# A change to a kernel

A Trainium2 kernel in raw Bass for eight cores. Each change is traced through the code before it is run; then its result is given, and at the end why.

## The inputs

From the reference program:

~~~python
kernel_name = 'mk_sandwich_d1_jaxref_2048_734a41'
def setup_inputs(seed: int = 0):
    np.random.seed(seed)
    _w = jnp.asarray
    def _L0_attn_setup():
        import jax, jax.numpy as jnp
        import numpy as np
        B, S, D, H = (2, 2048, 2048, 16)
        HD = D // H
        key = jax.random.key(seed)
        ks = jax.random.split(key, 5)
        scale = 0.02
        return {'hidden_states': jax.random.normal(ks[0], (B, S, D), dtype=jnp.float32), 'Wqkv_w': jax.random.normal(ks[1], (3 * D, D), dtype=jnp.float32) * scale, 'Wqkv_b': jax.random.normal(ks[2], (3 * D,), dtype=jnp.float32) * scale, 'out_w': jax.random.normal(ks[3], (D, D), dtype=jnp.float32) * scale, 'out_b': jax.random.normal(ks[4], (D,), dtype=jnp.float32) * scale}
    _L0_attn_in = _L0_attn_setup()
    def _L0_ffn_setup():
        import jax, jax.numpy as jnp
        import numpy as np
        LHS_BITS = 8
        RHS_BITS = 8
        def fake_quant(x, bits, axes):
            qmax = 2.0 ** (bits - 1) - 1.0
            amax = jnp.max(jnp.abs(x), axis=axes, keepdims=True)
            scale = jnp.where(amax > 0, amax / qmax, jnp.ones_like(amax))
            q = jnp.clip(jnp.round(x / scale), -qmax, qmax) * scale
            return x + jax.lax.stop_gradient(q - x)
        key = jax.random.key(seed)
        k1, k2, k3 = jax.random.split(key, 3)
        B, S, D, F = (4, 2048, 2048, 2048)
        x = jax.random.normal(k1, (B, S, D), dtype=jnp.float32)
        kernel = jax.random.normal(k2, (D, F), dtype=jnp.float32) * (1.0 / np.sqrt(D))
        bias = jax.random.normal(k3, (F,), dtype=jnp.float32) * 0.02
        return {'x': x, 'kernel': kernel, 'bias': bias}
    _L0_ffn_in = _L0_ffn_setup()
    _d = {
        "L0_attn_hidden_states": _L0_attn_in["hidden_states"],
        "L0_attn_Wqkv_w": _L0_attn_in["Wqkv_w"],
        "L0_attn_Wqkv_b": _L0_attn_in["Wqkv_b"],
        "L0_attn_out_w": _L0_attn_in["out_w"],
        "L0_attn_out_b": _L0_attn_in["out_b"],
        "L0_ffn_kernel": _L0_ffn_in["kernel"],
        "L0_ffn_bias": _L0_ffn_in["bias"],
    }
    _x0 = _d["L0_attn_hidden_states"]
    _d["L0_attn_hidden_states"] = jax.random.normal(jax.random.fold_in(jax.random.key(seed), 1), (4, 4096, 2048), dtype=_x0.dtype)
    del _x0
    return _d
~~~

## The kernel

This version passes the check below.

~~~python
import numpy as np
from contextlib import ExitStack
import concourse.bass as bass
import concourse.mybir as mybir
from concourse.bass_utils import run_bass_kernel_spmd
F32 = mybir.dt.float32
BF16 = mybir.dt.bfloat16
I32 = mybir.dt.int32
AF = mybir.ActivationFunctionType
OP = mybir.AluOpType
AX = mybir.AxisListType.X
B, S, D, H, HD = 4, 4096, 2048, 16, 128
TA, TO = 4096, 2048
DC = 16
SMS = 0.08838834764831845
NCORE = 8
def v_group(t, vg):
    if vg >= 2:
        return 256 + 32 * (vg - 2) + t
    if t >= 16:
        return 224 + 16 * vg + t - 16
    return 4 * vg + t if t < 4 else 2 * t + vg
def v_count(n):
    return n if n < 32 else n - 192
Q0, K0 = 32, 96
G_CHUNKS = [3, 3, 3, 3, 2, 3, 3, 3, 3, 3, 3]
G_FIRST = [sum(G_CHUNKS[:g]) for g in range(11)]
NG = 11
DEN_G = 4
NT = 64
HEADROOM = 60.0
ROUND = 12582912.0
def build_program():
    nc = bass.Bass("TRN2", target_bir_lowering=False)
    x_in = nc.dram_tensor("x", [TA, D], F32, kind="ExternalInput").ap()
    wqk = nc.dram_tensor("wqk", [128, 32 * 2048], F32, kind="ExternalInput").ap()
    wv_d = nc.dram_tensor("wv", [128, 4 * 8192], F32, kind="ExternalInput").ap()
    wo_d = nc.dram_tensor("wo", [128, 16 * 2048], F32, kind="ExternalInput").ap()
    kern_d = nc.dram_tensor("kern", [128, 16 * 2048], F32, kind="ExternalInput").ap()
    kernT_d = nc.dram_tensor("kernT", [128, 16 * 2048], F32, kind="ExternalInput").ap()
    bqkv_d = nc.dram_tensor("bqkv", [128, 48], F32, kind="ExternalInput").ap()
    bvrow_d = nc.dram_tensor("bvrow", [1, 2048], F32, kind="ExternalInput").ap()
    obrow_d = nc.dram_tensor("obrow", [1, 2048], F32, kind="ExternalInput").ap()
    fbrow_d = nc.dram_tensor("fbrow", [1, 2048], F32, kind="ExternalInput").ap()
    out_d = nc.dram_tensor("out", [TO, D], F32, kind="ExternalOutput").ap()
    khh = nc.dram_tensor("khh", [H, 128, TA], BF16, kind="Internal").ap()
    vhh = nc.dram_tensor("vhh", [32, 128, 2048], BF16, kind="Internal").ap()
    qhh = nc.dram_tensor("qhh", [H, 128, TO], BF16, kind="Internal").ap()
    ctxh = nc.dram_tensor("ctxh", [H, 128, TO], BF16, kind="Internal").ap()
    sksh = nc.dram_tensor("sksh", [2048], F32, kind="Internal").ap()
    skrh = nc.dram_tensor("skrh", [2048], F32, kind="Internal").ap()
    nqh = nc.dram_tensor("nqh", [H, TO], BF16, kind="Internal").ap()
    mkh = nc.dram_tensor("mkh", [4, 32], F32, kind="Internal").ap()
    nch = nc.dram_tensor("nch", [H, TO], BF16, kind="Internal").ap()
    bqh = nc.dram_tensor("bqh", [1, 2048], BF16, kind="Internal").ap()
    ctx = ExitStack()
    E = ctx.enter_context
    def sem(name):
        return E(nc.semaphore(name))
    def pair(name):
        return [sem(name + "0"), sem(name + "1")]
    stage_end = sem("stage_end")
    bias_ld, fb_ld = sem("bias_ld"), sem("fb_ld")
    kt_ld, kt_max = pair("kt_ld"), sem("kt_max")
    skale_ok, skale_st = sem("skale_ok"), sem("skale_st")
    const_ok, fbias_ok, fbias_st = sem("const_ok"), sem("fbias_ok"), sem("fbias_st")
    x_ld = pair("x_ld")
    ln1_v, ln1_s, ident_ok = sem("ln1_v"), sem("ln1_s"), sem("ident_ok")
    h1t_mm, h1t_ev = sem("h1t_mm"), sem("h1t_ev")
    w_ld = pair("w_ld")
    wv0_ld = [sem("wv0_ld%d" % i) for i in range(4)]
    wv_ld = [None, sem("wv1_ld"), sem("wv2_ld"), sem("wv3_ld")]
    bv_ld = sem("bv_ld")
    proj_mm, proj_ev = sem("proj_mm"), sem("proj_ev")
    qk_st = [sem("qk_st%d" % i) for i in range(4)]
    v_st = pair("v_st")
    sq_ok, nrm_mm, nrm_ev = sem("sq_ok"), sem("nrm_mm"), sem("nrm_ev")
    nq_st, kmax_ok, mk_st, bnd_ld = pair("nq_st"), sem("kmax_ok"), sem("mk_st"), sem("bnd_ld")
    bnd_v, bnd_s, shift_ok, shift_st = sem("bnd_v"), sem("bnd_s"), sem("shift_ok"), sem("shift_st")
    sk_ld = sem("sk_ld")
    k_ld, v_ld, q_ld = pair("k_ld"), pair("v_ld"), pair("q_ld")
    kern_ld, kern_q = sem("kern_ld"), sem("kern_q")
    s_mm, p_exp, pv_mm, ctx_ev = sem("s_mm"), sem("p_exp"), sem("pv_mm"), sem("ctx_ev")
    acc_ok, den_ok, den_mm, den_ev = sem("acc_ok"), sem("den_ok"), sem("den_mm"), sem("den_ev")
    ctx_st = [sem("ctx_st%d" % i) for i in range(4)]
    wo_ld = [sem("wo_ld%d" % i) for i in range(4)]
    ob_ld, bq_ld, ct_ld = sem("ob_ld"), sem("bq_ld"), pair("ct_ld")
    xr_ld = [sem("xr_ld%d" % i) for i in range(4)]
    out_mm, ffn_mm, xqt_mm, xqt_ev = sem("out_mm"), sem("ffn_mm"), sem("xqt_mm"), sem("xqt_ev")
    var_ok, rstd_ok, nm_ok, t_ok = sem("var_ok"), sem("rstd_ok"), sem("nm_ok"), sem("t_ok")
    m3_ok, c_ok, inv_ok, cs_ok, q_ok = sem("m3_ok"), sem("c_ok"), sem("inv_ok"), sem("cs_ok"), sem("q_ok")
    z_ev, zs_ok, zr_ok, ab_ok, u_ok = sem("z_ev"), sem("zs_ok"), sem("zr_ok"), sem("ab_ok"), sem("u_ok")
    out_ok, out_st = sem("out_ok"), pair("out_st")
    ones_f = E(nc.sbuf_tensor("ones_f", [1, 128], F32))
    ones_rbf = E(nc.sbuf_tensor("ones_rbf", [1, 128], BF16))
    epsv = E(nc.sbuf_tensor("epsv", [128, 1], F32))
    bqkv = E(nc.sbuf_tensor("bqkv_sb", [128, 48], F32))
    smal = E(nc.sbuf_tensor("smal", [128, 16], F32))
    sm1 = E(nc.sbuf_tensor("sm1", [1, 16], F32))
    skT = E(nc.sbuf_tensor("skT", [128, 16], F32))
    skpT = E(nc.sbuf_tensor("skpT", [128, 16], F32))
    skrT = E(nc.sbuf_tensor("skrT", [128, 16], F32))
    onesm = E(nc.sbuf_tensor("onesm", [128, 128], BF16))
    ident = E(nc.sbuf_tensor("ident", [128, 128], BF16))
    st1 = ExitStack()
    A1 = st1.enter_context
    h1fm = A1(nc.sbuf_tensor("h1fm", [128, 16 * 4096], BF16))
    wvb = [A1(nc.sbuf_tensor("wvb0", [128, 8192], BF16)), A1(nc.sbuf_tensor("wvb1", [128, 8192], BF16))]
    wfc = [A1(nc.sbuf_tensor("wfc0", [128, 2048], BF16)), A1(nc.sbuf_tensor("wfc1", [128, 2048], BF16))]
    bvB = A1(nc.sbuf_tensor("bvB", [128, 2048], BF16))
    qk = [A1(nc.sbuf_tensor("qk%d" % i, [128, 512], BF16)) for i in range(4)]
    sq = [A1(nc.sbuf_tensor("sq%d" % i, [128, 512], BF16)) for i in range(4)]
    vst = [A1(nc.sbuf_tensor("vst0", [128, 512], BF16)), A1(nc.sbuf_tensor("vst1", [128, 512], BF16))]
    nqrow = [A1(nc.sbuf_tensor("nqrow0", [128, 512], BF16)), A1(nc.sbuf_tensor("nqrow1", [128, 512], BF16))]
    nk2 = A1(nc.sbuf_tensor("nk2", [128, 32], F32))
    bn1 = A1(nc.sbuf_tensor("bn1", [128, 24], F32))
    mv1 = [A1(nc.sbuf_tensor("mv10", [128, 2], F32)), A1(nc.sbuf_tensor("mv11", [128, 2], F32))]
    nm1 = [A1(nc.sbuf_tensor("nm10", [128, 1], F32)), A1(nc.sbuf_tensor("nm11", [128, 1], F32))]
    rs1 = [A1(nc.sbuf_tensor("rs10", [128, 2], F32)), A1(nc.sbuf_tensor("rs11", [128, 2], F32))]
    st1x = ExitStack()
    xst = [st1x.enter_context(nc.sbuf_tensor("xst0", [128, 2048], F32)),
           st1x.enter_context(nc.sbuf_tensor("xst1", [128, 2048], F32))]
    h1t = st1x.enter_context(nc.sbuf_tensor("h1t", [128, 2048], BF16))
    st1x.close()
    ktst = [A1(nc.sbuf_tensor("ktst0", [128, 2048], F32)), A1(nc.sbuf_tensor("ktst1", [128, 2048], F32))]
    fb_row, bq_row = ktst[0][0:1, :], ktst[1][0:1, 0:1024].bitcast(BF16)
    kmax = A1(nc.sbuf_tensor("kmax", [128, 9], F32))
    bndq = A1(nc.sbuf_tensor("bndq", [128, 256], BF16))
    bnd = A1(nc.sbuf_tensor("bnd", [128, 256], F32))
    shift = A1(nc.sbuf_tensor("shift", [128, 256], BF16))
    st1.close()
    ps3 = ExitStack()
    psS = [ps3.enter_context(nc.psum_tensor("psS0", [128, 1536], F32)),
           ps3.enter_context(nc.psum_tensor("psS1", [128, 1536], F32))]
    psO = [ps3.enter_context(nc.psum_tensor("psO0", [128, 512], F32)),
           ps3.enter_context(nc.psum_tensor("psO1", [128, 512], F32))]
    ps3.close()
    ps1 = ExitStack()
    psT = ps1.enter_context(nc.psum_tensor("psT", [128, 2048], BF16))
    psN = [ps1.enter_context(nc.psum_tensor("psN0", [128, 512], F32)),
           ps1.enter_context(nc.psum_tensor("psN1", [128, 512], F32))]
    ps1.close()
    psY = E(nc.psum_tensor("psY", [128, 2048], F32))
    ps4 = ExitStack()
    psQ = ps4.enter_context(nc.psum_tensor("psQ", [128, 2048], BF16))
    ps4.close()
    psF = E(nc.psum_tensor("psF", [128, 2048], F32))
    psB = [psF[:, k * 512:(k + 1) * 512] for k in range(4)]
    st3a = ExitStack()
    kq = st3a.enter_context(nc.sbuf_tensor("kq", [128, 16 * 2048], BF16))
    wob3 = st3a.enter_context(nc.sbuf_tensor("wob3", [128, 8192], BF16))
    ctxt0 = st3a.enter_context(nc.sbuf_tensor("ctxt0", [128, 2048], BF16))
    st3 = ExitStack()
    A3 = st3.enter_context
    Kh = [A3(nc.sbuf_tensor("Kh0", [128, 4096], BF16))]
    Vh = [A3(nc.sbuf_tensor("Vh0", [128, 4096], BF16))]
    Qh = [A3(nc.sbuf_tensor("Qh0", [128, 2048], BF16))]
    negc = [A3(nc.sbuf_tensor("negc0", [128, 2048], BF16))]
    SKb = A3(nc.sbuf_tensor("SKb", [128, 2048], F32))
    RSKb = A3(nc.sbuf_tensor("RSKb", [128, 2048], F32))
    kst = A3(nc.sbuf_tensor("kst0", [128, 2048], F32))
    Kh.append(A3(nc.sbuf_tensor("Kh1", [128, 4096], BF16)))
    Vh.append(A3(nc.sbuf_tensor("Vh1", [128, 4096], BF16)))
    Qh.append(A3(nc.sbuf_tensor("Qh1", [128, 2048], BF16)))
    negc.append(A3(nc.sbuf_tensor("negc1", [128, 2048], BF16)))
    P = [A3(nc.sbuf_tensor("P%d" % i, [128, 3072 if i < 5 else 1536], BF16)) for i in range(6)]
    acc = A3(nc.sbuf_tensor("acc", [128, 3072], BF16))
    acc2 = A3(nc.sbuf_tensor("acc2", [128, 1536], BF16))
    acc3 = A3(nc.sbuf_tensor("acc3", [128, 512], BF16))
    accb = A3(nc.sbuf_tensor("accb", [128, 512], BF16))
    ctxst = [A3(nc.sbuf_tensor("ctxst0", [128, 512], BF16)), A3(nc.sbuf_tensor("ctxst1", [128, 512], BF16))]
    rden = A3(nc.sbuf_tensor("rden", [128, 512], F32))
    st3.close()
    st4 = ExitStack()
    A4 = st4.enter_context
    wob = [A4(nc.sbuf_tensor("wob%d" % i, [128, 8192], BF16)) for i in range(3)] + [wob3]
    ctxt = [ctxt0, A4(nc.sbuf_tensor("ctxt1", [128, 2048], BF16))]
    xt = [A4(nc.sbuf_tensor("xt%d" % i, [128, 2048], BF16)) for i in range(4)]
    xc = A4(nc.sbuf_tensor("xc", [128, 2048], F32))
    xq = A4(nc.sbuf_tensor("xq", [128, 2048], BF16))
    xqT = A4(nc.sbuf_tensor("xqT", [128, 2048], BF16))
    zt = [A4(nc.sbuf_tensor("zt0", [128, 2048], F32)), A4(nc.sbuf_tensor("zt1", [128, 2048], F32))]
    zq = A4(nc.sbuf_tensor("zq", [128, 2048], BF16))
    bqB = A4(nc.sbuf_tensor("bqB", [128, 2048], BF16))
    obr = A4(nc.sbuf_tensor("obr", [128, 512], BF16))
    bnO = A4(nc.sbuf_tensor("bnO", [128, 24], F32))
    bnX = A4(nc.sbuf_tensor("bnX", [128, 24], F32))
    bnZ = A4(nc.sbuf_tensor("bnZ", [128, 24], F32))
    mvO = A4(nc.sbuf_tensor("mvO", [128, 2], F32))
    mvX = A4(nc.sbuf_tensor("mvX", [128, 2], F32))
    mvZ = A4(nc.sbuf_tensor("mvZ", [128, 2], F32))
    var2 = A4(nc.sbuf_tensor("var2", [128, 2], F32))
    rstd2 = A4(nc.sbuf_tensor("rstd2", [128, 2], F32))
    nm = A4(nc.sbuf_tensor("nm", [128, 1], F32))
    m3 = A4(nc.sbuf_tensor("m3", [128, 1], F32))
    r3 = A4(nc.sbuf_tensor("r3", [128, 2], F32))
    amax = A4(nc.sbuf_tensor("amax", [128, 2], F32))
    sx = [A4(nc.sbuf_tensor("sx0", [128, 1], F32)), A4(nc.sbuf_tensor("sx1", [128, 1], F32))]
    zmax = A4(nc.sbuf_tensor("zmax", [128, 8], F32))
    za = A4(nc.sbuf_tensor("za", [128, 1], F32))
    zb = A4(nc.sbuf_tensor("zb", [128, 1], F32))
    st4.close()
    st3a.close()
    def sync_program(e):
        def load_ctx(i):
            e.dma_start(ctxt[i % 2][:].rearrange("p (h t) -> p h t", h=H),
                        ctxh[:, :, i * 128:(i + 1) * 128].transpose([1, 0, 2])).then_inc(ct_ld[i % 2], 16)
        def store_out(j):
            e.wait_ge(out_ok, j + 1)
            e.dma_start(out_d[j * 128:(j + 1) * 128, :], zt[j % 2][:]).then_inc(out_st[j % 2], 16)
        def load_x(i):
            if i >= 2:
                e.wait_ge(ln1_s, i - 1)
            e.dma_start(xst[i % 2][:], x_in[i * 128:(i + 1) * 128, :]).then_inc(x_ld[i % 2], 16)
        def store_v(t, vg):
            m = v_count(v_group(t, vg))
            e.wait_ge(proj_ev, v_group(t, vg) + 1)
            e.dma_start(vhh[t][:, vg * 512:(vg + 1) * 512], vst[m % 2][:]).then_inc(v_st[m % 2], 16)
        def store_norms(head):
            e.wait_ge(nrm_ev, head + 1)
            e.dma_start(nqh[head:head + 1, :].rearrange("o (r f) -> (o r) f", r=4),
                        nqrow[head % 2][0:128:32, :]).then_inc(nq_st[head % 2], 16)
        load_x(0)
        load_x(1)
        e.dma_start(bqkv[:], bqkv_d[:]).then_inc(bias_ld, 16)
        for k in range(4):
            e.wait_ge(wv0_ld[k], 16)
        load_x(2)
        load_x(3)
        e.wait_ge(wv_ld[1], 16)
        load_x(4)
        for t in range(4):
            store_v(t, 0)
        load_x(5)
        for t in range(4):
            store_v(t, 1)
        for t in range(4, 16):
            if t + 2 < 16:
                load_x(t + 2)
            store_v(t, 0)
            store_v(t, 1)
        load_x(16)
        load_x(17)
        for fc in range(16):
            for tt in range(4):
                n = Q0 + 4 * fc + tt
                e.wait_ge(proj_ev, n + 1)
                e.dma_start(qhh[fc, :, tt * 512:(tt + 1) * 512], qk[n % 4][:]).then_inc(qk_st[n % 4], 16)
            if fc + 18 < 32:
                load_x(fc + 18)
            if fc >= 1:
                store_norms(fc - 1)
        for fc in range(16):
            if fc == 0:
                e.wait_ge(ln1_s, 32)
            if fc >= 2:
                e.wait_ge(kt_max, fc - 1)
            e.dma_start(ktst[fc % 2][:], kernT_d[:, fc * 2048:(fc + 1) * 2048]).then_inc(kt_ld[fc % 2], 16)
            for tt in range(8):
                n = K0 + 8 * fc + tt
                e.wait_ge(proj_ev, n + 1)
                e.dma_start(khh[fc, :, tt * 512:(tt + 1) * 512], qk[n % 4][:]).then_inc(qk_st[n % 4], 16)
            if fc == 0:
                store_norms(15)
        e.wait_ge(kt_max, 16)
        e.dma_start(fb_row, fbrow_d[:]).then_inc(fb_ld, 16)
        e.wait_ge(skale_ok, 1)
        e.dma_start(sksh.rearrange("(c p) -> p c", p=128), skpT[:],
                    allow_slow_non_contiguous=True).then_inc(skale_st, 16)
        e.dma_start(skrh.rearrange("(c p) -> p c", p=128), skrT[:],
                    allow_slow_non_contiguous=True).then_inc(skale_st, 16)
        e.wait_ge(kmax_ok, 1)
        e.dma_start(mkh[:], nk2[0:128:32, :]).then_inc(mk_st, 16)
        e.wait_ge(nq_st[0], 128)
        e.wait_ge(nq_st[1], 128)
        e.dma_start(bndq[:], nqh.rearrange("h (b f) -> (h b) f", b=8)).then_inc(bnd_ld, 16)
        e.wait_ge(mk_st, 16)
        for head in range(H):
            e.dma_start(kmax[head * 8:(head + 1) * 8, 0:8].rearrange("p (r c) -> p r c", r=4),
                        mkh[:, 2 * head:2 * head + 2].partition_broadcast(8),
                        allow_slow_non_contiguous=True).then_inc(bnd_ld, 16)
        for t in range(16, 32):
            store_v(t, 0)
        e.wait_ge(fbias_ok, 1)
        e.dma_start(bqh[:], bq_row).then_inc(fbias_st, 16)
        e.wait_ge(shift_ok, 1)
        e.dma_start(nch.rearrange("h (b f) -> (h b) f", b=8), shift[:]).then_inc(shift_st, 16)
        for t in range(16, 32):
            store_v(t, 1)
        for vg in (2, 3):
            for t in range(32):
                store_v(t, vg)
        for k in range(4):
            e.wait_ge(qk_st[k], 16 * 48)
        e.wait_ge(v_st[0], 16 * 64)
        e.wait_ge(v_st[1], 16 * 64)
        e.wait_ge(skale_st, 32)
        e.wait_ge(fbias_st, 16)
        e.wait_ge(shift_st, 16)
        e.drain().then_inc(stage_end, 1)
        e.wait_ge(stage_end, 5)
        def load_head(h):
            p = h % 2
            if h >= 2:
                e.wait_ge(pv_mm, 4 * NG * (h - 1))
            e.dma_start(Kh[p][:], khh[h][:, :]).then_inc(k_ld[p], 16)
            e.dma_start(Vh[p][:], vhh[:, :, h * 128:(h + 1) * 128].transpose([1, 0, 2])).then_inc(v_ld[p], 16)
            e.dma_start(Qh[p][:], qhh[h][:, :]).then_inc(q_ld[p], 16)
            e.dma_start(negc[p][0:96:32, :], nch[h:h + 1, :].broadcast_to([3, TO])).then_inc(q_ld[p], 16)
        load_head(0)
        e.dma_start(SKb[:], sksh.rearrange("(o f) -> o f", o=1).broadcast_to([128, 2048])).then_inc(sk_ld, 16)
        e.dma_start(RSKb[:], skrh.rearrange("(o f) -> o f", o=1).broadcast_to([128, 2048])).then_inc(sk_ld, 16)
        for t in range(NT):
            h, qt = t // 4, t % 4
            if t % 3 == 0 and t < 48:
                if t >= 3:
                    e.wait_ge(kern_q, t // 3)
                e.dma_start(kst[:], kern_d[:, t // 3 * 2048:(t // 3 + 1) * 2048]).then_inc(kern_ld, 16)
            if qt == 0 and h + 1 < H:
                load_head(h + 1)
            e.wait_ge(ctx_ev, t + 1)
            e.dma_start(ctxh[h, :, qt * 512:(qt + 1) * 512], ctxst[t % 2][:]).then_inc(ctx_st[qt], 16)
            if t == 60:
                e.wait_ge(ctx_st[0], 256)
                load_ctx(0)
        e.wait_ge(stage_end, 8)
        e.dma_start(bqB[:], bqh.broadcast_to([128, 2048])).then_inc(bq_ld, 16)
        for i in range(1, 16):
            if i % 4 == 0:
                e.wait_ge(ctx_st[i // 4], 256)
            if i >= 2:
                e.wait_ge(out_mm, 4 * (i - 1))
            load_ctx(i)
            if i >= 4:
                store_out(i - 4)
        for i in range(12, 16):
            store_out(i)
        e.wait_ge(out_st[0], 128)
        e.wait_ge(out_st[1], 128)
    def gpsimd_program(e):
        e.memset(ident[:], 1.0)
        e.drain()
        e.affine_select(ident[:], ident[:], [[-1, 128]], OP.is_equal, 0.0, base=0,
                        channel_multiplier=1).then_inc(ident_ok, 1)
        for k in range(4):
            e.dma_start(wvb[0][:, k * 2048:(k + 1) * 2048], wv_d[:, k * 2048:(k + 1) * 2048]).then_inc(wv0_ld[k], 16)
        e.dma_start(bvB[:], bvrow_d[:].broadcast_to([128, 2048])).then_inc(bv_ld, 16)
        e.wait_ge(x_ld[1], 32)
        e.dma_start(wvb[1][:], wv_d[:, 8192:16384]).then_inc(wv_ld[1], 16)
        e.wait_ge(x_ld[0], 16 * 7)
        for fc in range(32):
            if fc >= 2:
                e.wait_ge(proj_mm, Q0 + 4 * (fc - 1) if fc <= 17 else K0 + 8 * (fc - 17))
            e.dma_start(wfc[fc % 2][:], wqk[:, fc * 2048:(fc + 1) * 2048]).then_inc(w_ld[fc % 2], 16)
        e.wait_ge(proj_mm, v_group(31, 0) + 1)
        e.dma_start(wvb[0][:], wv_d[:, 2 * 8192:3 * 8192]).then_inc(wv_ld[2], 16)
        e.wait_ge(proj_mm, v_group(31, 1) + 1)
        e.dma_start(wvb[1][:], wv_d[:, 3 * 8192:]).then_inc(wv_ld[3], 16)
        e.drain().then_inc(stage_end, 1)
        e.wait_ge(stage_end, 5)
        wo_v = wo_d.rearrange("p (dc f) -> p dc f", dc=16)
        def load_wo(fg):
            e.dma_start(wob[fg][:].rearrange("p (dc f) -> p dc f", dc=16),
                        wo_v[:, :, fg * 512:(fg + 1) * 512]).then_inc(wo_ld[fg], 16)
        load_wo(3)
        e.wait_ge(pv_mm, 4 * NG * 15)
        e.wait_ge(kern_q, 16)
        load_wo(0)
        load_wo(1)
        load_wo(2)
        e.wait_ge(stage_end, 8)
        e.dma_start(obr[0:128:32, :], obrow_d.rearrange("o (r f) -> (o r) f", r=4)).then_inc(ob_ld, 16)
        for i in range(16):
            if i >= 4:
                e.wait_ge(out_ok, i - 3)
            e.dma_start(xt[i % 4][:], x_in[i * 128:(i + 1) * 128, :]).then_inc(xr_ld[i % 4], 16)
    def tensor_program(e):
        def turn(i):
            e.wait_ge(ln1_s, i + 1)
            if i >= 1:
                e.wait_ge(h1t_ev, i)
            for dc in range(DC):
                tr = e.transpose(psT[:, dc * 128:(dc + 1) * 128], h1t[:, dc * 128:(dc + 1) * 128], ident[:])
            tr.then_inc(h1t_mm, 1)
        def project_v(t, vg):
            n = v_group(t, vg)
            e.wait_ge(h1t_ev, t + 1)
            if n >= 4:
                e.wait_ge(proj_ev, n - 3)
            for dc in range(DC):
                if n == 0 and dc % 4 == 0:
                    e.wait_ge(wv0_ld[dc // 4], 16)
                mm = e.matmul(psB[n % 4], h1fm[:, dc * 4096 + t * 128:dc * 4096 + (t + 1) * 128],
                              wvb[vg % 2][:, dc * 512:(dc + 1) * 512], start=(dc == 0), stop=(dc == DC - 1))
            mm.then_inc(proj_mm, 1)
        def project_qk(n, fc, tt):
            e.wait_ge(proj_ev, n - 3)
            for dc in range(DC):
                mm = e.matmul(psB[n % 4], wfc[fc % 2][:, dc * 128:(dc + 1) * 128],
                              h1fm[:, dc * 4096 + tt * 512:dc * 4096 + (tt + 1) * 512],
                              start=(dc == 0), stop=(dc == DC - 1))
            mm.then_inc(proj_mm, 1)
        def norms(u):
            e.wait_ge(sq_ok, u + 1)
            if u >= 2:
                e.wait_ge(nrm_ev, u - 1)
            for k in range(4):
                mm = e.matmul(psN[u % 2][32 * k:32 * k + 32, :], onesm[:, 0:32], sq[k][:],
                              start=True, stop=True, tile_position=(0, 32 * k), skip_group_check=True)
            mm.then_inc(nrm_mm, 1)
        e.wait_ge(ident_ok, 1)
        turn(0)
        for t in range(4):
            if t < 3:
                turn(t + 1)
            project_v(t, 0)
        e.wait_ge(wv_ld[1], 16)
        for t in range(4):
            if t == 2:
                turn(4)
            project_v(t, 1)
        for t in range(4, 16):
            if t < 15:
                turn(t + 1)
            project_v(t, 0)
            project_v(t, 1)
        for fc in range(16):
            e.wait_ge(w_ld[fc % 2], 16 * (fc // 2 + 1))
            for tt in range(4):
                project_qk(Q0 + 4 * fc + tt, fc, tt)
            turn(16 + fc)
            if fc >= 1:
                norms(fc - 1)
        for fc in range(16):
            e.wait_ge(w_ld[fc % 2], 16 * (8 + fc // 2 + 1))
            if fc == 0:
                e.wait_ge(h1t_ev, 32)
            for half in range(2):
                for tt in range(4 * half, 4 * half + 4):
                    project_qk(K0 + 8 * fc + tt, fc, tt)
                norms(15 + 2 * fc + half)
        for t in range(16, 32):
            project_v(t, 0)
            if t == 16:
                norms(47)
        for t in range(16, 32):
            project_v(t, 1)
        for vg in (2, 3):
            e.wait_ge(wv_ld[vg], 16)
            for t in range(32):
                project_v(t, vg)
        e.drain().then_inc(stage_end, 1)
        e.wait_ge(stage_end, 5)
        def values(n):
            t, g = n // NG, n % NG
            h = t // 4
            if g == 0:
                if t >= 2:
                    e.wait_ge(ctx_ev, t - 1)
                if t % 4 == 0:
                    e.wait_ge(v_ld[h % 2], 16 * (h // 2 + 1))
            for j in range(G_CHUNKS[g]):
                kc = G_FIRST[g] + j
                col = j * 512 + (G_CHUNKS[g - 1] * 512 if g % 2 else 0)
                mm = e.matmul(psO[t % 2][:], Vh[h % 2][:, kc * 128:(kc + 1) * 128], P[g // 2][:, col:col + 512],
                              start=(kc == 0), stop=(kc == 31), skip_group_check=True)
            mm.then_inc(pv_mm, 1)
        n = 0
        for t in range(NT):
            h, qt = t // 4, t % 4
            p = h % 2
            if qt == 0:
                e.wait_ge(k_ld[p], 16 * (h // 2 + 1))
                e.wait_ge(q_ld[p], 32 * (h // 2 + 1))
            for g in range(NG):
                if n >= 2:
                    e.wait_ge(p_exp, n - 1)
                if t >= 1 and g == DEN_G:
                    e.wait_ge(den_ok, t)
                    e.matmul(psS[n % 2][:, 1024:1536], onesm[:], accb[:], start=True, stop=True).then_inc(den_mm, 1)
                if t >= 1 and g == DEN_G + 2:
                    e.wait_ge(den_ev, t)
                for j in range(G_CHUNKS[g]):
                    r = 32 * j
                    e.matmul(psS[n % 2][:, j * 512:(j + 1) * 512], onesm[r:r + 1, :],
                             negc[p][r:r + 1, qt * 512:(qt + 1) * 512], start=True, stop=False)
                for j in range(G_CHUNKS[g]):
                    kc = G_FIRST[g] + j
                    mm = e.matmul(psS[n % 2][:, j * 512:(j + 1) * 512], Kh[p][:, kc * 128:(kc + 1) * 128],
                                  Qh[p][:, qt * 512:(qt + 1) * 512], start=False, stop=True)
                mm.then_inc(s_mm, 1)
                if n >= 2:
                    values(n - 2)
                n += 1
        e.wait_ge(p_exp, n)
        values(n - 2)
        values(n - 1)
        e.wait_ge(den_ok, NT)
        e.matmul(psS[0][:, 1024:1536], onesm[:], accb[:], start=True, stop=True).then_inc(den_mm, 1)
        e.drain().then_inc(stage_end, 1)
        e.wait_ge(stage_end, 8)
        e.wait_ge(ob_ld, 16)
        for i in range(18):
            if i < 16:
                e.wait_ge(ct_ld[i % 2], 16 * (i // 2 + 1))
                if i >= 1:
                    e.wait_ge(t_ok, i)
                for fg in range(4):
                    r = 32 * fg
                    e.matmul(psY[:, fg * 512:(fg + 1) * 512], onesm[r:r + 1, :], obr[r:r + 1, :],
                             start=True, stop=False, tile_position=(r, 0))
                for fg in range(4):
                    e.wait_ge(wo_ld[fg], 16)
                    for dc in range(DC):
                        mm = e.matmul(psY[:, fg * 512:(fg + 1) * 512], ctxt[i % 2][:, dc * 128:(dc + 1) * 128],
                                      wob[fg][:, dc * 512:(dc + 1) * 512], start=False, stop=(dc == DC - 1))
                    mm.then_inc(out_mm, 1)
            if i >= 2:
                j = i - 2
                e.wait_ge(xqt_ev, 2 * (j + 1))
                for fg in range(4):
                    if j >= 1:
                        e.wait_ge(z_ev, 4 * (j - 1) + fg + 1)
                    for dc in range(DC):
                        mm = e.matmul(psF[:, fg * 512:(fg + 1) * 512], xqT[:, dc * 128:(dc + 1) * 128],
                                      kq[:, dc * 2048 + fg * 512:dc * 2048 + (fg + 1) * 512],
                                      start=(dc == 0), stop=(dc == DC - 1))
                    mm.then_inc(ffn_mm, 1)
            if 1 <= i <= 16:
                e.wait_ge(q_ok, i)
                if i >= 2:
                    e.wait_ge(z_ev, 4 * (i - 2) + 2)
                for dc in range(DC):
                    tr = e.transpose(psQ[:, dc * 128:(dc + 1) * 128], xq[:, dc * 128:(dc + 1) * 128], ident[:])
                    if dc % 8 == 7:
                        tr.then_inc(xqt_mm, 1)
    def vector_program(v):
        v.memset(ones_f[:], 1.0)
        v.memset(ones_rbf[:], 1.0)
        v.memset(epsv[:], 1e-5)
        v.memset(smal[:], 0.0)
        v.memset(onesm[:], 1.0)
        v.memset(sm1[:], 0.0).then_inc(const_ok, 1)
        def layer_norm(i):
            v.wait_ge(x_ld[i % 2], 16 * (i // 2 + 1))
            if i >= 2:
                v.wait_ge(ln1_s, i - 1)
            for c in range(4):
                v.bn_stats(bn1[:, c * 6:(c + 1) * 6], xst[i % 2][:, c * 512:(c + 1) * 512])
            v.drain()
            v.bn_aggr(mv1[i % 2][:], bn1[:])
            v.drain()
            v.tensor_scalar_mul(nm1[i % 2][:], mv1[i % 2][:, 0:1], -1.0).then_inc(ln1_v, 1)
            v.drain()
        def evict_v(t, vg):
            n = v_group(t, vg)
            m = v_count(n)
            if m >= 2:
                v.wait_ge(v_st[m % 2], 16 * (m // 2))
            v.wait_ge(proj_mm, n + 1)
            v.tensor_add(vst[m % 2][:], psB[n % 4], bvB[:, vg * 512:(vg + 1) * 512]).then_inc(proj_ev, 1)
        def evict_qk(n, fc):
            if n >= Q0 + 4:
                v.wait_ge(qk_st[n % 4], 16 * ((n - Q0) // 4))
            v.wait_ge(proj_mm, n + 1)
            if n % 4 == 0:
                v.drain()
            v.tensor_scalar(qk[n % 4][:], psB[n % 4], bqkv[:, fc:fc + 1], None, OP.add).then_inc(proj_ev, 1)
        def squares(u):
            if u >= 1:
                v.wait_ge(nrm_mm, u)
            v.drain()
            for k in range(4):
                sqr = v.tensor_mul(sq[k][:], qk[k][:], qk[k][:])
            sqr.then_inc(sq_ok, 1)
        def keep_norms(u):
            v.wait_ge(nrm_mm, u + 1)
            if u < 16:
                if u >= 2:
                    v.wait_ge(nq_st[u % 2], 16 * (u // 2))
                v.tensor_copy(nqrow[u % 2][:], psN[u % 2][:]).then_inc(nrm_ev, 1)
            else:
                v.reduce_max(nk2[:, u - 16:u - 15], psN[u % 2][:], axis=AX).then_inc(nrm_ev, 1)
        layer_norm(0)
        layer_norm(1)
        layer_norm(2)
        v.wait_ge(bv_ld, 16)
        for t in range(4):
            if t == 0:
                layer_norm(3)
            evict_v(t, 0)
            if t == 2:
                layer_norm(4)
        for t in range(4):
            if t == 2:
                layer_norm(5)
            evict_v(t, 1)
        for t in range(4, 16):
            if t + 2 < 16:
                layer_norm(t + 2)
            evict_v(t, 0)
            evict_v(t, 1)
        v.wait_ge(bias_ld, 16)
        for fc in range(16):
            layer_norm(16 + fc)
            for tt in range(4):
                evict_qk(Q0 + 4 * fc + tt, fc)
            squares(fc)
            if fc >= 1:
                keep_norms(fc - 1)
        for fc in range(16):
            for half in range(2):
                u = 16 + 2 * fc + half
                for tt in range(4 * half, 4 * half + 4):
                    evict_qk(K0 + 8 * fc + tt, 16 + fc)
                squares(u)
                keep_norms(u - 1)
            v.wait_ge(kt_ld[fc % 2], 16 * (fc // 2 + 1))
            v.reduce_max(skT[:, fc:fc + 1], ktst[fc % 2][:], axis=AX,
                         apply_absolute_value=True).then_inc(kt_max, 1)
        v.drain()
        v.tensor_scalar_max(skT[:], skT[:], 1e-30)
        v.drain()
        v.reciprocal(skrT[:], skT[:])
        v.drain()
        v.tensor_scalar_mul(skrT[:], skrT[:], 127.0)
        v.tensor_scalar_mul(skpT[:], skT[:], 1.0 / 127.0).then_inc(skale_ok, 1)
        evict_v(16, 0)
        keep_norms(47)
        v.drain().then_inc(kmax_ok, 1)
        evict_v(17, 0)
        v.wait_ge(fb_ld, 16)
        v.reduce_max(sm1[0:1, 0:1], fb_row, axis=AX, apply_absolute_value=True)
        v.drain()
        v.tensor_scalar(sm1[0:1, 1:2], sm1[0:1, 0:1], 1.0 / 127.0, 1e-30, OP.mult, OP.max)
        v.drain()
        v.reciprocal(sm1[0:1, 2:3], sm1[0:1, 1:2])
        v.drain()
        v.tensor_scalar(fb_row, fb_row, sm1[0:1, 2:3], None, OP.mult)
        evict_v(18, 0)
        v.drain()
        v.tensor_scalar(fb_row, fb_row, ROUND, ROUND, OP.add, OP.subtract)
        v.drain()
        v.tensor_scalar(bq_row, fb_row, sm1[0:1, 1:2], None, OP.mult).then_inc(fbias_ok, 1)
        for t in range(19, 32):
            evict_v(t, 0)
            if t == 24:
                v.wait_ge(bnd_ld, 16 * 17)
                v.reduce_max(kmax[:, 8:9], kmax[:, 0:8], axis=AX)
                v.drain()
                v.tensor_scalar(bnd[:], bndq[:], kmax[:, 8:9], 1e-12, OP.mult, OP.max).then_inc(bnd_v, 1)
            if t == 28:
                v.wait_ge(bnd_s, 1)
                v.tensor_scalar(shift[:], bnd[:], -1.01, HEADROOM / SMS, OP.mult, OP.add).then_inc(shift_ok, 1)
        for t in range(16, 32):
            evict_v(t, 1)
        for vg in (2, 3):
            for t in range(32):
                evict_v(t, vg)
        v.drain().then_inc(stage_end, 1)
        v.wait_ge(stage_end, 5)
        v.wait_ge(sk_ld, 32)
        def quant_kernel(h, step):
            if step == 0:
                v.wait_ge(kern_ld, 16 * (h + 1))
                v.tensor_mul(kst[:], kst[:], RSKb[:])
                v.drain()
            elif step == 1:
                v.tensor_scalar(kst[:], kst[:], ROUND, ROUND, OP.add, OP.subtract)
                v.drain()
            elif step == 2:
                v.tensor_mul(kq[:, h * 2048:(h + 1) * 2048], kst[:], SKb[:]).then_inc(kern_q, 1)
        def normalise_context(t, slot):
            h, qt = t // 4, t % 4
            v.wait_ge(den_mm, t + 1)
            v.drain()
            v.tensor_copy(rden[:], psS[slot][:, 1024:1536]).then_inc(den_ev, 1)
            v.drain()
            v.reciprocal(rden[:], rden[:])
            v.wait_ge(pv_mm, NG * (t + 1))
            if t >= 2:
                v.wait_ge(ctx_st[(t - 2) % 4], 16 * ((t - 2) // 4 + 1))
            v.drain()
            v.tensor_mul(ctxst[t % 2][:], psO[t % 2][:], rden[:]).then_inc(ctx_ev, 1)
        for t in range(NT):
            n = t * NG
            if t >= 1:
                normalise_context(t - 1, (n + DEN_G) % 2)
            v.wait_ge(p_exp, n + 4)
            v.tensor_add(acc[:], P[0][:], P[1][:]).then_inc(acc_ok, 1)
            if t < 48:
                quant_kernel(t // 3, t % 3)
            v.wait_ge(p_exp, n + 6)
            v.drain()
            v.tensor_add(acc[:, 0:2560], acc[:, 0:2560], P[2][:, 0:2560]).then_inc(acc_ok, 1)
            v.wait_ge(p_exp, n + 8)
            v.drain()
            v.tensor_add(acc[:], acc[:], P[3][:]).then_inc(acc_ok, 1)
            v.wait_ge(p_exp, n + 10)
            v.drain()
            v.tensor_add(acc[:], acc[:], P[4][:]).then_inc(acc_ok, 1)
            v.drain()
            v.tensor_add(acc2[:], acc[:, 0:1536], acc[:, 1536:3072])
            v.wait_ge(p_exp, n + 11)
            v.drain()
            v.tensor_add(acc2[:], acc2[:], P[5][:]).then_inc(acc_ok, 1)
            v.drain()
            v.tensor_add(acc3[:], acc2[:, 0:512], acc2[:, 512:1024])
            v.drain()
            v.tensor_add(accb[:], acc3[:], acc2[:, 1024:1536]).then_inc(den_ok, 1)
        normalise_context(NT - 1, 0)
        v.drain().then_inc(stage_end, 1)
        v.wait_ge(stage_end, 8)
        v.memset(var2[:], 1.0)
        v.wait_ge(bq_ld, 16)
        def stats(into, of, c):
            return v.bn_stats(into[:, c * 6:(c + 1) * 6], of[:, c * 512:(c + 1) * 512])
        def project_stats(i, c):
            if i < 16:
                v.wait_ge(out_mm, 4 * i + c + 1)
                stats(bnO, psY, c)
        def relu_scale(j):
            v.drain()
            v.reduce_max(zmax[:, 4:5], zmax[:, 0:4], axis=AX)
            v.drain()
            v.tensor_scalar(zmax[:, 5:6], zmax[:, 4:5], 1.0 / 127.0, 1e-30, OP.mult, OP.max)
            v.drain()
            v.reciprocal(zmax[:, 6:7], zmax[:, 5:6]).then_inc(zs_ok, 1)
        def input_scale(j):
            v.wait_ge(c_ok, j + 1)
            v.reduce_max(amax[:, 0:1], xc[:], axis=AX, apply_absolute_value=True)
            v.drain()
            v.tensor_scalar(amax[:, 0:1], amax[:, 0:1], 1.0 / 127.0, 1e-30, OP.mult, OP.max)
            v.drain()
            v.reciprocal(amax[:, 1:2], amax[:, 0:1]).then_inc(inv_ok, 1)
            v.tensor_mul(sx[j % 2][:], amax[:, 0:1], r3[:, 1:2])
        def round_input(j):
            v.wait_ge(cs_ok, j + 1)
            if j >= 1:
                v.wait_ge(xqt_mm, 2 * j)
            v.tensor_scalar(xq[:], xc[:], ROUND, ROUND, OP.add, OP.subtract).then_inc(q_ok, 1)
        def round_output(j):
            v.wait_ge(zr_ok, j + 1)
            v.tensor_scalar(zq[:], zt[j % 2][:], ROUND, ROUND, OP.add, OP.subtract)
            v.drain()
            for c in range(4):
                stats(bnZ, zq, c)
        def variances(i):
            v.drain()
            if i < 16:
                v.bn_aggr(mvO[:], bnO[:])
            if i >= 3:
                v.bn_aggr(mvZ[:], bnZ[:])
            v.drain()
            if i < 16:
                v.tensor_copy(var2[:, 0:1], mvO[:, 1:2])
            if i >= 3:
                v.tensor_scalar(var2[:, 1:2], mvZ[:, 1:2], zmax[:, 5:6], zmax[:, 5:6], OP.mult, OP.mult)
            v.drain().then_inc(var_ok, 1)
        def evict_ffn(j, c):
            if 0 <= j < 16:
                z = zt[j % 2][:, c * 512:(c + 1) * 512]
                if j >= 2 and c == 0:
                    v.wait_ge(out_st[j % 2], 16 * (j // 2))
                v.wait_ge(ffn_mm, 4 * j + c + 1)
                v.scalar_tensor_tensor(z, psF[:, c * 512:(c + 1) * 512], sx[j % 2][:, 0:1],
                                       bqB[:, c * 512:(c + 1) * 512], OP.mult, OP.add).then_inc(z_ev, 1)
                v.drain()
                v.reduce_max(zmax[:, c:c + 1], z, axis=AX)
        for i in range(19):
            j = i - 3
            project_stats(i, 0)
            if j >= 0:
                relu_scale(j)
            if 1 <= i <= 16:
                input_scale(i - 1)
            project_stats(i, 1)
            if j >= 0:
                round_output(j)
            project_stats(i, 2)
            if 1 <= i <= 16:
                round_input(i - 1)
            project_stats(i, 3)
            if i < 16 or j >= 0:
                variances(i)
            evict_ffn(i - 2, 0)
            if i < 16 or j >= 0:
                v.wait_ge(rstd_ok, i + 1)
            if i < 16:
                v.scalar_tensor_tensor(nm[:], mvO[:, 0:1], -1.0, rstd2[:, 0:1], OP.mult, OP.mult).then_inc(nm_ok, 1)
            if j >= 0:
                v.tensor_mul(za[:], zmax[:, 5:6], rstd2[:, 1:2])
                v.drain()
                v.scalar_tensor_tensor(zb[:], mvZ[:, 0:1], -1.0, za[:], OP.mult, OP.mult).then_inc(ab_ok, 1)
            evict_ffn(i - 2, 1)
            if i < 16:
                v.wait_ge(t_ok, i + 1)
                v.wait_ge(xr_ld[i % 4], 16 * (i // 4 + 1))
                v.tensor_add(xt[i % 4][:], xc[:], xt[i % 4][:])
                v.drain()
                for c in range(4):
                    stats(bnX, xt[i % 4], c)
                v.drain()
                v.bn_aggr(mvX[:], bnX[:])
                v.drain()
                v.tensor_scalar_mul(m3[:], mvX[:, 0:1], -1.0).then_inc(m3_ok, 1)
            evict_ffn(i - 2, 2)
            if j >= 0:
                v.wait_ge(u_ok, j + 1)
                v.tensor_add(zt[j % 2][:], zt[j % 2][:], xt[j % 4][:]).then_inc(out_ok, 1)
            evict_ffn(i - 2, 3)
    def scalar_program(s):
        h1fm_v = h1fm[:].rearrange("p (c t) -> p c t", c=16)
        def move_h1(i):
            s.wait_ge(h1t_mm, i + 1)
            s.activation(h1fm_v[:, :, i * 128:(i + 1) * 128], psT[:].rearrange("p (c t) -> p c t", c=16),
                         AF.Copy).then_inc(h1t_ev, 1)
        s.wait_ge(const_ok, 1)
        for i in range(33):
            if i >= 16:
                move_h1(i - 1)
            if i < 32:
                rs, nm_i = rs1[i % 2], nm1[i % 2]
                s.wait_ge(ln1_v, i + 1)
                s.activation(rs[:, 0:1], mv1[i % 2][:, 1:2], AF.Ln, bias=epsv[:, 0:1])
                s.drain()
                s.activation(rs[:, 0:1], rs[:, 0:1], AF.Exp, scale=-0.5)
                s.drain()
                s.activation(rs[:, 1:2], nm_i[:], AF.Identity, scale=rs[:, 0:1])
                s.drain()
            if i >= 1:
                s.wait_ge(h1t_mm, i)
            if i < 32:
                s.activation(h1t[:], xst[i % 2][:], AF.Identity, bias=rs[:, 1:2], scale=rs[:, 0:1]).then_inc(ln1_s, 1)
            if 1 <= i < 16:
                move_h1(i - 1)
        s.wait_ge(bnd_v, 1)
        s.activation(bnd[:], bnd[:], AF.Ln)
        s.drain()
        s.activation(bnd[:], bnd[:], AF.Exp, scale=0.5).then_inc(bnd_s, 1)
        s.drain().then_inc(stage_end, 1)
        s.wait_ge(stage_end, 5)
        n = 0
        for t in range(NT):
            h, qt = t // 4, t % 4
            for g in range(NG):
                s.wait_ge(s_mm, n + 1)
                if t >= 1 and g in (0, 4, 6, 8, 10):
                    s.wait_ge(acc_ok, 5 * (t - 1) + (1 if g == 0 else g // 2))
                w = G_CHUNKS[g] * 512
                col = G_CHUNKS[g - 1] * 512 if g % 2 else 0
                s.activation(P[g // 2][:, col:col + w], psS[n % 2][:, 0:w], AF.Exp,
                             scale=SMS).then_inc(p_exp, 1)
                n += 1
        s.drain().then_inc(stage_end, 1)
        s.wait_ge(stage_end, 8)
        xqT_v = xqT[:].rearrange("p (k f) -> p k f", k=2)
        for i in range(19):
            j = i - 3
            if 2 <= i <= 17:
                for k in range(2):
                    s.wait_ge(xqt_mm, 2 * (i - 2) + k + 1)
                    s.activation(xqT_v[:, k, :], psQ[:, k * 1024:(k + 1) * 1024], AF.Copy).then_inc(xqt_ev, 1)
            if j >= 0:
                s.wait_ge(zs_ok, j + 1)
                s.activation(zt[j % 2][:], zt[j % 2][:], AF.Relu, scale=zmax[:, 6:7]).then_inc(zr_ok, 1)
            if 1 <= i <= 16:
                s.wait_ge(inv_ok, i)
                s.activation(xc[:], xc[:], AF.Identity, scale=amax[:, 1:2]).then_inc(cs_ok, 1)
            if i < 16 or j >= 0:
                s.wait_ge(var_ok, i + 1)
                s.activation(rstd2[:], var2[:], AF.Ln, bias=epsv[:, 0:1])
                s.drain()
                s.activation(rstd2[:], rstd2[:], AF.Exp, scale=-0.5).then_inc(rstd_ok, 1)
            if i < 16:
                s.wait_ge(nm_ok, i + 1)
                s.activation(xc[:], psY[:], AF.Identity, bias=nm[:, 0:1], scale=rstd2[:, 0:1]).then_inc(t_ok, 1)
            if j >= 0:
                s.wait_ge(ab_ok, j + 1)
                s.activation(zt[j % 2][:], zq[:], AF.Identity, bias=zb[:, 0:1], scale=za[:, 0:1]).then_inc(u_ok, 1)
            if i < 16:
                s.wait_ge(m3_ok, i + 1)
                s.activation(xc[:], xt[i % 4][:], AF.Identity, bias=m3[:, 0:1])
                s.activation(r3[:, 0:1], mvX[:, 1:2], AF.Ln, bias=epsv[:, 0:1])
                s.drain()
                s.activation(r3[:, 1:2], r3[:, 0:1], AF.Exp, scale=-0.5).then_inc(c_ok, 1)
    with nc.Block() as blk:
        @blk.sync
        def _(eng):
            sync_program(eng)
        @blk.gpsimd
        def _(eng):
            gpsimd_program(eng)
        @blk.tensor
        def _(eng):
            tensor_program(eng)
        @blk.vector
        def _(eng):
            vector_program(eng)
        @blk.scalar
        def _(eng):
            scalar_program(eng)
    ctx.close()
    return nc
def _arrange(inputs):
    Wqkv = np.asarray(inputs["L0_attn_Wqkv_w"], np.float32)
    Wo = np.asarray(inputs["L0_attn_out_w"], np.float32)
    bq = np.asarray(inputs["L0_attn_Wqkv_b"], np.float32)
    ob = np.asarray(inputs["L0_attn_out_b"], np.float32)
    kern = np.asarray(inputs["L0_ffn_kernel"], np.float32)
    fb = np.asarray(inputs["L0_ffn_bias"], np.float32)
    WqkvT = Wqkv.T
    wqk = np.ascontiguousarray(
        WqkvT[:, :4096].reshape(16, 128, 32, 128).transpose(1, 2, 0, 3)
        .reshape(128, 32 * 2048))
    wv = np.ascontiguousarray(
        WqkvT[:, 4096:].reshape(16, 128, 4, 512).transpose(1, 2, 0, 3)
        .reshape(128, 4 * 8192))
    wo = np.ascontiguousarray(
        Wo.T.reshape(16, 128, 2048).transpose(1, 0, 2).reshape(128, 16 * 2048))
    kn = np.ascontiguousarray(
        kern.reshape(16, 128, 2048).transpose(1, 0, 2).reshape(128, 16 * 2048))
    kt = np.ascontiguousarray(
        kern.T.reshape(16, 128, 2048).transpose(1, 0, 2).reshape(128, 16 * 2048))
    bqkv = np.ascontiguousarray(bq[:6144].reshape(48, 128).T)
    return {
        "wqk": wqk, "wv": wv, "wo": wo, "kern": kn, "kernT": kt,
        "bqkv": bqkv,
        "bvrow": np.ascontiguousarray(bq[4096:6144][None, :]),
        "obrow": np.ascontiguousarray(ob[None, :]),
        "fbrow": np.ascontiguousarray(fb[None, :]),
    }
def kernel(L0_attn_hidden_states, L0_attn_Wqkv_w, L0_attn_Wqkv_b,
           L0_attn_out_w, L0_attn_out_b, L0_ffn_kernel, L0_ffn_bias):
    x = np.asarray(L0_attn_hidden_states, np.float32)
    shared = _arrange(dict(
        L0_attn_Wqkv_w=L0_attn_Wqkv_w, L0_attn_Wqkv_b=L0_attn_Wqkv_b,
        L0_attn_out_w=L0_attn_out_w, L0_attn_out_b=L0_attn_out_b,
        L0_ffn_kernel=L0_ffn_kernel, L0_ffn_bias=L0_ffn_bias))
    nc = build_program()
    in_maps = []
    for c in range(NCORE):
        seq, half = c // 2, c % 2
        own = x[seq, half * 2048:(half + 1) * 2048, :]
        par = x[seq, (1 - half) * 2048:(2 - half) * 2048, :]
        xa = np.ascontiguousarray(np.concatenate([own, par], axis=0))
        m = {"x": xa}
        m.update(shared)
        in_maps.append(m)
    res = run_bass_kernel_spmd(nc, in_maps, core_ids=list(range(NCORE)))
    out = np.empty((4, 4096, 2048), np.float32)
    for c in range(NCORE):
        seq, half = c // 2, c % 2
        out[seq, half * 2048:(half + 1) * 2048, :] = res.results[c]["out"]
    return out
~~~

## The check

Each version is built for the chip and then run in the instruction-level simulator with its race detector on. The run must end, and the outputs must be finite and agree with the reference within bounds. A version can fail by a data race, a semaphore race, a deadlock, NaN or inf, wrong values, a read of memory that it has not written, or a refusal by the build. The simulator fills memory that was never written with NaN and refuses most reads of bytes that still belong to an earlier tile.

## Change 1, to the kernel above

~~~diff
--- before.py
+++ after.py
@@ -23,10 +23,10 @@
 def v_count(n):
     return n if n < 32 else n - 192
 Q0, K0 = 32, 96
-G_CHUNKS = [3, 3, 3, 3, 2, 3, 3, 3, 3, 3, 3]
+G_CHUNKS = [3, 3, 3, 3, 3, 3, 2, 3, 3, 3, 3]
 G_FIRST = [sum(G_CHUNKS[:g]) for g in range(11)]
 NG = 11
-DEN_G = 4
+DEN_G = 6
 NT = 64
 HEADROOM = 60.0
 ROUND = 12582912.0
@@ -307,15 +307,18 @@
             e.dma_start(Vh[p][:], vhh[:, :, h * 128:(h + 1) * 128].transpose([1, 0, 2])).then_inc(v_ld[p], 16)
             e.dma_start(Qh[p][:], qhh[h][:, :]).then_inc(q_ld[p], 16)
             e.dma_start(negc[p][0:96:32, :], nch[h:h + 1, :].broadcast_to([3, TO])).then_inc(q_ld[p], 16)
+        def load_kernel(k):
+            if k >= 1:
+                e.wait_ge(kern_q, k)
+            e.dma_start(kst[:], kern_d[:, k * 2048:(k + 1) * 2048]).then_inc(kern_ld, 16)
         load_head(0)
         e.dma_start(SKb[:], sksh.rearrange("(o f) -> o f", o=1).broadcast_to([128, 2048])).then_inc(sk_ld, 16)
         e.dma_start(RSKb[:], skrh.rearrange("(o f) -> o f", o=1).broadcast_to([128, 2048])).then_inc(sk_ld, 16)
+        load_kernel(0)
         for t in range(NT):
             h, qt = t // 4, t % 4
-            if t % 3 == 0 and t < 48:
-                if t >= 3:
-                    e.wait_ge(kern_q, t // 3)
-                e.dma_start(kst[:], kern_d[:, t // 3 * 2048:(t // 3 + 1) * 2048]).then_inc(kern_ld, 16)
+            if t % 3 == 2 and t < 47:
+                load_kernel(t // 3 + 1)
             if qt == 0 and h + 1 < H:
                 load_head(h + 1)
             e.wait_ge(ctx_ev, t + 1)
@@ -684,18 +687,18 @@
             v.tensor_mul(ctxst[t % 2][:], psO[t % 2][:], rden[:]).then_inc(ctx_ev, 1)
         for t in range(NT):
             n = t * NG
-            if t >= 1:
-                normalise_context(t - 1, (n + DEN_G) % 2)
             v.wait_ge(p_exp, n + 4)
             v.tensor_add(acc[:], P[0][:], P[1][:]).then_inc(acc_ok, 1)
             if t < 48:
                 quant_kernel(t // 3, t % 3)
             v.wait_ge(p_exp, n + 6)
             v.drain()
-            v.tensor_add(acc[:, 0:2560], acc[:, 0:2560], P[2][:, 0:2560]).then_inc(acc_ok, 1)
+            v.tensor_add(acc[:], acc[:], P[2][:]).then_inc(acc_ok, 1)
+            if t >= 1:
+                normalise_context(t - 1, (n + DEN_G) % 2)
             v.wait_ge(p_exp, n + 8)
             v.drain()
-            v.tensor_add(acc[:], acc[:], P[3][:]).then_inc(acc_ok, 1)
+            v.tensor_add(acc[:, 0:2560], acc[:, 0:2560], P[3][:, 0:2560]).then_inc(acc_ok, 1)
             v.wait_ge(p_exp, n + 10)
             v.drain()
             v.tensor_add(acc[:], acc[:], P[4][:]).then_inc(acc_ok, 1)
~~~

### Trace

1. The hunks, in order.
   - `G_CHUNKS` moves its 2 from g=4 to g=6, and `DEN_G` goes from 4 to 6. This touches `G_FIRST`, the columns of `P[g//2]`, the psS slots, and the tensor waits on `den_ok` and `den_ev`.
   - Sync gains `load_kernel(k)`, called once before the t loop and then at `t % 3 == 2 and t < 47`. This touches `kst`, `kern_ld`, `kern_q`.
   - Vector calls `normalise_context(t - 1, ...)` after the `P[2]` add. The full-width add is now on `P[2]` and the 2560-wide add on `P[3]`.

2. Chunk arithmetic. 3·6+2+3·4 = 32. `G_FIRST` becomes 0,3,6,9,12,15,18,20,23,26,29, and group 10 ends at chunk 31, so `stop=(kc == 31)` is still reached once and `kc == 0` once. Columns come from `G_CHUNKS[g - 1] * 512 if g % 2 else 0` in both the scalar and the tensor program. For g=5 this is 1536..3072 of `P[2]`. For g=6 it is 0..1024 of `P[3]`, and for g=7 it is 1024..2560. `P[0..4]` are 3072 wide and `P[5]` holds g=10 in 1536, so every access is in bounds.

3. Is an unwritten column of P read? Columns 2560..3072 of `P[3]` are never written now. Vector reads `P[3][:, 0:2560]` after `p_exp, n + 8`, which covers g=6 and g=7. It reads all of `P[2]` after `p_exp, n + 6`, which covers g=4 and g=5. Each 512-column block is one chunk of the same queries, so adding `P[3]` blocks 0..4 into `acc` blocks 0..4 keeps the later fold of six blocks into `accb` equal to the sum over 32 chunks. The read set matches the written set.

4. Can scalar overwrite P too early? Scalar waits at g in (0,4,6,8,10) for `5 * (t - 1) + (1 if g == 0 else g // 2)`. The `acc_ok` increments of an iteration are still P0+P1, P2, P3, P4, P5 in that order. At t=1, g=4 waits for 2 (P2 read), g=6 for 3 (P3 read). Tensor's reads of the old P come from `values(n - 11)`, issued far before the matmul whose `s_mm` scalar waits for. By the Trainium skill's TensorE page, MATMULs complete in program order, so `s_mm` covers those reads.

5. The denominator's bank. At t≥1, g=6, tensor writes `psS[n % 2][:, 1024:1536]`. That group has two chunks, so the scores and the exp use columns 0..1024 only, which are banks 0 and 1 of the slot. The denominator has bank 2 alone. The previous user of bank 2 in this slot is group 4, whose exp is covered by `p_exp, n - 1` ahead of the matmul. The next user is g=8, in the same parity, preceded by `den_ev, t` because `g == DEN_G + 2`. For t=1: n=17, slot 1, and vector passes `(11 + 6) % 2` = 1. For t=2: n=28, slot 0, and (22+6)%2 = 0. PSUM page: engines collide per bank and quadrant, and here the vector copy has its bank to itself until `den_ev`.

6. The last denominator goes into `psS[0]` after `p_exp, n` with n=704, and vector uses slot 0 under `den_mm` ≥ 64. No earlier reader remains, since all 704 exps have finished.

7. Does the moved `normalise_context` deadlock? In iteration t vector waits for `p_exp` n+6, then `den_mm` t. Tensor issues that matmul at g=6, needing `p_exp` n+5 and `den_ok` t; the latter comes at the end of vector iteration t-1. The exps of g=0..5 need their scores, which precede g=6 on tensor, and `acc_ok` at most 5(t-1)+2, done in iteration t-1. Tensor stops at g=8 for `den_ev` t; vector reaches its copy without needing g=6's exp or later. At t=1: `p_exp` 17, `den_ok` 1, `den_mm` 1, `den_ev` 1. At t=63: `p_exp` 699, `den_mm` 63. The chain is acyclic.

8. The later `ctx_ev`. `values` with g=0 of t waits for t-1, run at tensor g=2 of t. The increment t-1 comes from normalise(t-2) in vector iteration t-1, which needs only tensor's g=6 of t-1. So `psO[t % 2]` is not overwritten before its read, and there is no loop. The wait `pv_mm` NG·t inside normalise(t-1) is met by tensor at g=1 of t. After t=63 the tail call gives `ctx_ev` 64.

9. `accb`: vector rewrites it at the end of iteration t, and the earlier `den_mm` ≥ t wait in the same iteration orders this after the matmul's read. `acc`: the first add of iteration t now follows the `accb` add with no normalise between. `acc` was last read by the `acc2` add, and three drains follow that add before `accb`, so the overwrite is ordered. `normalise_context` itself drains before the copy, before the multiply and after the copy. The reciprocal follows a drain. The `P[3]` add has a drain in front of it, which covers the `P[2]` add's result in `acc`. Same-engine reads of fresh data are thus separated.

10. `load_kernel`. Calls are k=0 before the loop, then t=2→1, 5→2, ..., 44→15; t=47 is excluded, so there are 16 loads. Each k≥1 waits for `kern_q` k, which vector raises at iteration 3k-1, step 2, after reading `kst`. One transfer is in flight at a time, so `kern_ld` 16(h+1) is met only by the intended loads. Vector iteration 3 waits for `kern_ld` 32, issued by sync at t=2.

11. Does sync block a party it waits on? At t=2 sync has passed `ctx_ev` 2, raised in vector iteration 2 after step 2 raised `kern_q` 1. The wait is therefore already met. At t=8 it precedes `load_head(3)`, and `kern_q` 3 needs only head 2, loaded at t=4. The `ctx_st` wait in normalise(t-1) concerns t-3, stored by sync on an earlier trip. No cycle closes.

12. The overlay. GpSimd loads `wob[0..2]` over `Kh0`, `Vh0`, `Qh0`, `negc0`, `SKb`, `RSKb`, `kst` after `pv_mm` 660 and `kern_q` 16. The sixteenth `kst` load is complete before that quantisation, so the earlier prefetch adds no late write. Tile sizes are unaltered.

13. The riskiest new access is the denominator matmul into bank 2 of the g=6 slot, closed by `p_exp, n - 1` before it and `den_ev` at `DEN_G + 2`. The moved normalise is closed by the order of `den_ok`, `den_mm` and `den_ev`. No fault was found, and the forecast is that the version passes.

Verdict before the run: it passes the check (chance of passing: 95 in 100).

### Result

The version passed the check. It also gave the right result on a Trainium2 chip.

## Why change 1 passed

A near version deadlocked:

~~~text
DeadlockException: Deadlock detected!
simulate(): machine quiescent with 5 timeline(s) still parked — deadlock:
  Core 0: DVE waits for SP, SP waits for DVE.
  Core 0: DVE is stuck at I-19380 (EventSemaphore, just before kernel.py:666): kern_ld (Sem155) is 16 and must be >= 32. SP I-877 (DMACopy, kernel.py:318) would add 16, but comes 3 instructions after I-874, where SP is stuck; 14 more instructions would add to it.
  Core 0: SP is stuck at I-874 (EventSemaphore, just before kernel.py:322): ctx_ev (Sem160) is 2 and must be >= 3. DVE I-19394 (TensorTensor, kernel.py:684) would add 1, but comes 14 instructions after I-19380, where DVE is stuck; 61 more instructions would add to it.
[cut]
~~~

From that version to this one:

~~~diff
--- before.py
+++ after.py
@@ -308,13 +308,16 @@
             e.dma_start(Qh[p][:], qhh[h][:, :]).then_inc(q_ld[p], 16)
             e.dma_start(negc[p][0:96:32, :], nch[h:h + 1, :].broadcast_to([3, TO])).then_inc(q_ld[p], 16)
+        def load_kernel(k):
+            if k >= 1:
+                e.wait_ge(kern_q, k)
+            e.dma_start(kst[:], kern_d[:, k * 2048:(k + 1) * 2048]).then_inc(kern_ld, 16)
         load_head(0)
         e.dma_start(SKb[:], sksh.rearrange("(o f) -> o f", o=1).broadcast_to([128, 2048])).then_inc(sk_ld, 16)
         e.dma_start(RSKb[:], skrh.rearrange("(o f) -> o f", o=1).broadcast_to([128, 2048])).then_inc(sk_ld, 16)
+        load_kernel(0)
         for t in range(NT):
             h, qt = t // 4, t % 4
-            if t % 3 == 0 and t < 48:
-                if t >= 3:
-                    e.wait_ge(kern_q, t // 3)
-                e.dma_start(kst[:], kern_d[:, t // 3 * 2048:(t // 3 + 1) * 2048]).then_inc(kern_ld, 16)
+            if t % 3 == 2 and t < 47:
+                load_kernel(t // 3 + 1)
             if qt == 0 and h + 1 < H:
                 load_head(h + 1)
~~~

The sharpest risk is the load of `kst`. Vector now runs `quant_kernel(t // 3, t % 3)` before `normalise_context(t - 1, ...)`, so iteration 3 waits for `kern_ld` 32 before it can raise `ctx_ev` 3.

In the near version sync issues that load at the top of trip 3, behind trip 2's `e.wait_ge(ctx_ev, t + 1)`. The message shows this cycle: DVE has `kern_ld` at 16 and needs 32, SP has `ctx_ev` at 2 and needs 3, and each missing increment sits behind the other's wait.

In this version `load_kernel(0)` stands before the loop, and `if t % 3 == 2 and t < 47` issues load 1 at the top of trip 2, ahead of the wait for `ctx_ev` 3. Its own wait, `e.wait_ge(kern_q, k)` with k=1, is met by then: trip 1 passed `ctx_ev` 2, which vector raises in iteration 2 after that iteration's `kern_q` increment. The same holds up to trip 44 and load 15.

In the kernel before the change `normalise_context` stood ahead of `quant_kernel`, which allowed the late load.

The rule comes from the code and the message: an in-order queue must not place the producer of a count behind a wait that needs that count's consumer.

The trace in hindsight. Steps 10 and 11 decide it: load 1 goes out at trip 2, and its `kern_q` wait is already met. They do not say outright that the load precedes the wait for `ctx_ev` 3.

Step 8 is false in "which needs only tensor's g=6 of t-1": vector iteration t-1 also passes `kern_ld` when t-1 is a multiple of 3 below 48, and `normalise_context` also waits for `ctx_st` from its t=2 on. The omitted `kern_ld` is the near version's deadlock.

Step 11 is false in "`kern_q` 3 needs only head 2": it also needs `kern_ld` 48, from load 2 at trip 5.

The pass settles the moved denominator bank and the narrower `P[3]` read for the check; the chip run gave the right result too.

To carry over. When a step that raises a semaphore is moved behind another wait on an in-order queue, check that the instruction meeting that wait does not itself sit, on its own queue, behind a wait for the moved increment.
